# A change to a kernel

A Trainium2 kernel in Tile. Each change is traced through the code before it is run; then its result is given, and at the end why.

## The reference

~~~python
import numpy as np
import jax
import jax.numpy as jnp
def _softmax(x, axis=-1):
    return jax.nn.softmax(x, axis=axis)
def _gelu(x):
    return jax.nn.gelu(x, approximate=True)
def _silu(x):
    return jax.nn.silu(x)
def _sigmoid(x):
    return jax.nn.sigmoid(x)
def _layernorm(x, axis=-1, eps=1e-05):
    m = jnp.mean(x, axis=axis, keepdims=True)
    v = jnp.var(x, axis=axis, keepdims=True)
    return (x - m) / jnp.sqrt(v + eps)
def _scatter_add(tgt, idx, src, axis=0):
    return tgt.at[idx].add(src)
def _segment_sum(src, seg, n):
    return jax.ops.segment_sum(src, seg, n)
kernel_name = 'mk_sandwich_d1_jaxref_r4_4b1031'
def setup_inputs(seed: int=0):
    np.random.seed(seed)
    _w = jnp.asarray
    def _L0_attn_setup():
        import jax, jax.numpy as jnp
        import numpy as np
        EPS = 1e-05
        key = jax.random.key(seed)
        ks = jax.random.split(key, 6)
        B, T, H = (4, 512, 512)
        scale = 2 ** (-2.5) * (6.0 / (H + H)) ** 0.5
        return {'hidden_states': jax.random.normal(ks[0], (B, T, H), dtype=jnp.float32), 'Wi': jax.random.normal(ks[1], (H, H), dtype=jnp.float32) * scale, 'Wf': jax.random.normal(ks[2], (H, H), dtype=jnp.float32) * scale, 'Wg': jax.random.normal(ks[3], (H, H), dtype=jnp.float32) * scale, 'Wo': jax.random.normal(ks[4], (H, H), dtype=jnp.float32) * scale, 'gnorm_w': jnp.ones((H,), dtype=jnp.float32)}
    _L0_attn_in = _L0_attn_setup()
    def _L0_ffn_setup():
        import jax, jax.numpy as jnp
        import numpy as np
        B, S, D, H = (4, 512, 512, 2048)
        def fwht(x):
            orig_shape = x.shape
            n = orig_shape[-1]
            x = x.reshape(-1, n)
            h = 1
            while h < n:
                xb = x.reshape(-1, n // (2 * h), 2, h)
                a = xb[:, :, 0, :]
                b = xb[:, :, 1, :]
                x = jnp.stack([a + b, a - b], axis=2).reshape(-1, n)
                h *= 2
            scale = jnp.asarray(1.0 / np.sqrt(n), dtype=x.dtype)
            return (x * scale).reshape(orig_shape)
        key = jax.random.key(seed)
        kx, k1, k2, k3 = jax.random.split(key, 4)
        x = jax.random.normal(kx, (B, S, D), dtype=jnp.float32)
        W1 = jax.random.normal(k1, (H, D), dtype=jnp.float32) * (1.0 / np.sqrt(D))
        W2 = jax.random.normal(k2, (D, H), dtype=jnp.float32) * (1.0 / np.sqrt(H))
        W3 = jax.random.normal(k3, (H, D), dtype=jnp.float32) * (1.0 / np.sqrt(D))
        return {'x': x, 'W1': W1, 'W2': W2, 'W3': W3}
    _L0_ffn_in = _L0_ffn_setup()
    _d = {'L0_attn_hidden_states': _L0_attn_in['hidden_states'], 'L0_attn_Wi': _L0_attn_in['Wi'], 'L0_attn_Wf': _L0_attn_in['Wf'], 'L0_attn_Wg': _L0_attn_in['Wg'], 'L0_attn_Wo': _L0_attn_in['Wo'], 'L0_attn_gnorm_w': _L0_attn_in['gnorm_w'], 'L0_ffn_W1': _L0_ffn_in['W1'], 'L0_ffn_W2': _L0_ffn_in['W2'], 'L0_ffn_W3': _L0_ffn_in['W3']}
    _x0 = _d['L0_attn_hidden_states']
    _d['L0_attn_hidden_states'] = jax.random.normal(jax.random.fold_in(jax.random.key(seed), 1), (4, 512, 512), dtype=_x0.dtype)
    del _x0
    return _d
def reference(L0_attn_hidden_states, L0_attn_Wi, L0_attn_Wf, L0_attn_Wg, L0_attn_Wo, L0_attn_gnorm_w, L0_ffn_W1, L0_ffn_W2, L0_ffn_W3):
    def _L0_attn_ref(hidden_states, Wi, Wf, Wg, Wo, gnorm_w):
        import jax, jax.numpy as jnp
        import numpy as np
        EPS = 1e-05
        i = jnp.einsum('bth,dh->btd', hidden_states, Wi)
        f = jnp.einsum('bth,dh->btd', hidden_states, Wf)
        g = jnp.einsum('bth,dh->btd', hidden_states, Wg)
        gate = jax.nn.sigmoid(f)
        v = jax.nn.silu(i) * (1.0 - gate)
        def combine(c1, c2):
            a1, b1 = c1
            a2, b2 = c2
            return (a1 * a2, a2 * b1 + b2)
        _, o = jax.lax.associative_scan(combine, (gate, v), axis=1)
        rms = o * jax.lax.rsqrt(jnp.mean(o * o, axis=-1, keepdims=True) + EPS)
        o = rms * gnorm_w * g * jax.nn.sigmoid(g)
        return jnp.einsum('btd,hd->bth', o, Wo)
    def _L0_ffn_ref(x, W1, W2, W3):
        import jax, jax.numpy as jnp
        import numpy as np
        B, S, D, H = (4, 512, 512, 2048)
        def fwht(x):
            orig_shape = x.shape
            n = orig_shape[-1]
            x = x.reshape(-1, n)
            h = 1
            while h < n:
                xb = x.reshape(-1, n // (2 * h), 2, h)
                a = xb[:, :, 0, :]
                b = xb[:, :, 1, :]
                x = jnp.stack([a + b, a - b], axis=2).reshape(-1, n)
                h *= 2
            scale = jnp.asarray(1.0 / np.sqrt(n), dtype=x.dtype)
            return (x * scale).reshape(orig_shape)
        up_gate = jnp.einsum('bsd,hd->bsh', x, W1)
        up_lin = jnp.einsum('bsd,hd->bsh', x, W3)
        hidden = jax.nn.silu(up_gate) * up_lin
        hidden = fwht(hidden)
        out = jnp.einsum('bsh,dh->bsd', hidden, W2)
        return out
    x = L0_attn_hidden_states
    x = x + _layernorm(_L0_attn_ref(_layernorm(x, axis=-1), L0_attn_Wi, L0_attn_Wf, L0_attn_Wg, L0_attn_Wo, L0_attn_gnorm_w), axis=-1)
    x = x + _layernorm(_L0_ffn_ref(_layernorm(x, axis=-1), L0_ffn_W1, L0_ffn_W2, L0_ffn_W3), axis=-1)
    return x
_drawn_inputs = setup_inputs
def setup_inputs(seed=0):
    import zlib
    import numpy as np
    out = dict(_drawn_inputs(seed))
    spreads = {'L0_attn_gnorm_w': (1.0, 0.2)}
    factors = {}
    for name, (base, spread) in spreads.items():
        noise = np.random.default_rng([zlib.crc32(name.encode()), seed]).standard_normal(out[name].shape)
        drawn = base * np.exp(spread * noise) if base else spread * noise
        out[name] = jnp.asarray(drawn.astype(out[name].dtype))
    for name, factor in factors.items():
        out[name] = (out[name] * factor).astype(out[name].dtype)
    return out
~~~

## The kernel

This version passes the check below.

~~~python
from collections import deque
from contextlib import ExitStack
from functools import partial
import concourse.bass as bass
import concourse.tile as tile
from concourse import mybir
from concourse.bass import ts
from concourse.masks import make_identity
from concourse._compat import with_exitstack
F32 = mybir.dt.float32
AF = mybir.ActivationFunctionType
ALU = mybir.AluOpType
P = 128
EPS = 1e-5
A11, A12, A21, A22, S1, S2, S4 = range(7)
S3 = A21
B11, B21, B22, B12, T1, T2, T4 = range(7)
T3 = B12
W2 = 0, 4, 5, 3, 6, 2, 1
ORDER = (
    ("P1", A11, B11, "X", True),
    ("P2", A12, B21, "Y", True),
    ("P6", S2, T2, "X", False),
    ("P5", S1, T1, "Z", True),
    ("P7", S3, T3, "X", False),
    ("P3", S4, B22, "Z", False),
    ("P4", A22, T4, "X", False),
)
@with_exitstack
def kernel_body(
    ctx: ExitStack,
    tc: tile.TileContext,
    x: bass.AP,
    wi: bass.AP,
    wf: bass.AP,
    wg: bass.AP,
    wo: bass.AP,
    gnorm: bass.AP,
    w1: bass.AP,
    w2: bass.AP,
    w3: bass.AP,
    had: bass.AP,
    out: bass.AP,
):
    nc = tc.nc
    B, T, D = x.shape
    FF = w1.shape[1]
    NT = T // P
    ND = D // P
    NF = FF // P
    NJ = NF // 2
    NU = NF // 2
    NS = 2
    H = T // 2
    URGENT, SOON = 400, 200
    assert B == 4 and T == 512 and D == 512
    const = ctx.enter_context(tc.tile_pool(name="const", bufs=1))
    xpool = ctx.enter_context(tc.tile_pool(name="x", bufs=3))
    stream = ctx.enter_context(tc.tile_pool(name="stream", bufs=5))
    stream2 = ctx.enter_context(tc.tile_pool(name="stream2", bufs=4))
    work = ctx.enter_context(tc.tile_pool(name="work", bufs=1))
    small = ctx.enter_context(tc.tile_pool(name="small", bufs=2))
    psum = ctx.enter_context(tc.tile_pool(name="psum", bufs=8, space=bass.MemoryType.PSUM))
    scratch = ctx.enter_context(
        tc.tile_pool(name="scratch", bufs=1, space=bass.MemoryType.DRAM)
    )
    ctx.enter_context(
        tc.manual_schedule(engines={mybir.EngineType.PE, mybir.EngineType.SP})
    )
    def bank(name):
        return psum.tile([P, 2, H], F32, tag="ps", name=name)
    fill = deque()
    def slot():
        if fill:
            make = fill.popleft()
            if make is not None:
                make()
    beside = {}
    acts = deque()
    scaled = deque()
    sums = deque()
    pace = {}
    FULL, SLOW, NONE = (
        {"P2": a, "P7": b, "P3": c}
        for a, b, c in ((1, 1, 3), (0, 1, 1), (0, 0, 0))
    )
    pace.update(FULL)
    def run(products, dense):
        pieces = {0: 1, 2: 1, 3: 1, 5: 1, 6: 1} if dense else {0: 1, 3: 2}
        for k, make in enumerate(products):
            make()
            for _ in range(min(pieces.get(k, 0), len(acts))):
                with behind("copy"):
                    acts.popleft()()
            for other in beside.pop(k, ()):
                other()
            if dense or k in (1, 3, 5, 6):
                slot()
    def flush():
        while fill:
            slot()
    xs = {}
    def load_x(b):
        xs[b] = xpool.tile([P, NT, D], F32, tag="x", name=f"x_{b}")
        for i in range(NT):
            eng = nc.scalar if b == 0 else nc.sync
            last = eng.dma_start(out=xs[b][:, i, :], in_=x[b, ts(i, P), :])
        return last
    saved = {}
    def combine_left(t, eng, steps=(0, 1)):
        if 0 in steps:
            eng.tensor_add(t[:, S1], t[:, A21], t[:, A22])
            eng.tensor_sub(t[:, S2], t[:, S1], t[:, A11])
        if 1 not in steps:
            return
        eng.tensor_sub(t[:, S3], t[:, A11], t[:, A21])
        return eng.tensor_sub(t[:, S4], t[:, A12], t[:, S2])
    def combine_right(t, eng):
        eng.tensor_sub(t[:, T1], t[:, B12], t[:, B11])
        read["T2"] = eng.tensor_sub(t[:, T2], t[:, B22], t[:, T1])
        eng.tensor_sub(t[:, T3], t[:, B22], t[:, B12])
        eng.tensor_sub(t[:, T4], t[:, B21], t[:, T2])
    def kept(key, t):
        name = "_".join(map(str, key))
        saved[key] = scratch.tile([P, 7, H], F32, tag=name, name=f"s_{name}")
        nc.gpsimd.dma_start(out=saved[key], in_=t)
    def stream_tile(key, b, pool=stream):
        return pool.tile([P, 7, H], F32, tag="w", name="_".join(map(str, (*key, b))))
    def again(key, b, pool=stream):
        t = stream_tile(key, b, pool)
        nc.sync.dma_start(out=t, in_=saved[key])
        return t
    def weight(src, name, m, b):
        key = name, m
        if key in saved:
            return again(key, b).rearrange("p s (c f) -> p s c f", c=2)
        t = stream_tile(key, b)
        half = src.shape[1] // 2
        for h in range(2):
            cols = slice(h * half + m * P, h * half + (m + 1) * P)
            nc.sync.dma_start(
                out=t[:, 2 * h : 2 * h + 2].rearrange("p k (c f) -> p (k c) f", c=2),
                in_=src[:, cols].rearrange("(p c) f -> p c f", p=P),
            )
        uncombined.append((key, t))
        return t.rearrange("p s (c f) -> p s c f", c=2)
    uncombined = []
    def combine_weights(n=None, steps=(0, 1)):
        for _ in range(len(uncombined) if n is None else n):
            key, t = uncombined.pop(0)
            read["combined"] = combine_left(t, nc.vector, steps)
            if 1 in steps:
                kept(key, t)
            else:
                uncombined.append((key, t))
    attn_w, ffn_w = {}, {}
    def load_attn_w(b, u):
        if u < 2:
            attn_w[b, u] = weight(wi, "wi", u, b), weight(wf, "wf", u, b)
        else:
            attn_w[b, u] = weight(wg, "wg", 0, b), weight(wg, "wg", 1, b)
    def load_ffn_w(b, m):
        ffn_w[b, m] = weight(w1, "w1", m, b), weight(w3, "w3", m, b)
    h_sb = const.tile([P, P], F32, tag="had", name="had")
    nc.sync.dma_start(out=h_sb, in_=had)
    gn_sb = const.tile([P, ND], F32, tag="gn", name="gn")
    def load_constants():
        nc.gpsimd.dma_start(out=gn_sb, in_=gnorm.rearrange("(c p) -> p c", p=P))
    ident = const.tile([P, P], F32, tag="ident", name="ident")
    make_identity(nc, ident)
    half_t = const.tile([P, 1], F32, tag="half", name="half")
    nc.vector.memset(half_t, 0.5)
    unused_t = const.tile([P, 1], F32, tag="unused", name="unused")
    power_t = const.tile([P, NT], F32, tag="power", name="power")
    nc.vector.memset(power_t, -0.5)
    ones_t = const.tile([P, 1], F32, tag="ones", name="ones")
    nc.vector.memset(ones_t, 1.0)
    read = {}
    def behind(what):
        return tc.issue_after(read[what].ins)
    def inverse_root(mv, eps, name):
        n = mv.shape[1]
        r = small.tile([P, n], F32, tag="rs", name=f"rs_{name}", bufs=8)
        if isinstance(eps, float):
            read["rs"] = nc.vector.tensor_scalar(r, mv[:, :, 1], eps, None, ALU.add)
        else:
            nc.vector.tensor_add(r, mv[:, :, 1], eps)
        read["power"] = nc.gpsimd.tensor_tensor(r, r, power_t[:, 0:n], ALU.pow)
        return r
    xns, xnd = {}, {}
    ON_TENSOR = ("a", 0), ("a", 1)
    def normalize_tiles(b, name, i0, n, later=False):
        if (name, b) not in xns:
            xns[name, b] = work.tile(
                [P, NT, D], F32, tag="wide", name=f"xn_{name}_{b}", bufs=3
            )
        t = xns[name, b]
        st = small.tile([P, n, 6], F32, tag=f"st{n}", name=f"st_{name}_{b}_{i0}")
        mv = small.tile([P, n, 2], F32, tag=f"mv{n}", name=f"mv_{name}_{b}_{i0}")
        for k in range(n):
            nc.vector.bn_stats(st[:, k, :], xs[b][:, i0 + k, :])
            nc.vector.bn_aggr(mv[:, k, :], st[:, k, :])
        r = inverse_root(mv, EPS, f"{name}_{b}_{i0}")
        nb = small.tile([P, n], F32, tag="nb", name=f"nb_{name}_{b}_{i0}", bufs=8)
        def bias():
            read["nb"] = nc.vector.scalar_tensor_tensor(
                nb, mv[:, :, 0], -1.0, r, ALU.mult, ALU.mult
            )
        if later != "bias":
            bias()
        def apply(tiles=range(n)):
            if later == "bias":
                bias()
            for k in tiles:
                x_t, to = xs[b][:, i0 + k, :], t[:, i0 + k, :]
                if (name, b) not in ON_TENSOR:
                    x_t = x_t.rearrange("p (i a c) -> p i c a", c=ND, a=32)
                    to = to.rearrange("p (i c a) -> p i c a", c=ND, a=32)
                read["xn"] = nc.scalar.activation(
                    to, x_t, AF.Identity, bias=nb[:, k : k + 1], scale=r[:, k : k + 1]
                )
            if (name, b) not in ON_TENSOR:
                if (name, b) not in xnd:
                    xnd[name, b] = scratch.tile(
                        [NT, P, D], F32, tag=f"xn_{name}_{b}", name=f"xnd_{name}_{b}"
                    )
                if tiles[-1] == n - 1:
                    nc.gpsimd.dma_start(
                        out=xnd[name, b][i0 : i0 + n].rearrange("t p d -> p t d"),
                        in_=t[:, i0 : i0 + n, :],
                    )
        if later:
            return apply
        apply()
    def normalize_first():
        for i in range(NT):
            with ExitStack() as order:
                if i:
                    order.enter_context(behind("rs" if i == 1 else "nb"))
                apply = normalize_tiles(0, "a", i, 1, "bias")
                if i == NT - 1:
                    return apply
                apply()
            read["xn", i] = read["xn"]
    class OutputNorm:
        def __init__(self, b, y, eps, name):
            self.b, self.y, self.eps, self.name = b, y, eps, name
            self.st = small.tile([P, NT, 2, 6], F32, tag="sto", name=f"st_{name}_{b}")
            self.mv = small.tile([P, NT, 2], F32, tag="mvo", name=f"mv_{name}_{b}")
        def quarter(self, i, j, tiles=(0, 1)):
            for t in tiles:
                nc.vector.bn_stats(
                    self.st[:, 2 * i + t, j, :], self.y[:, i, t, ts(j, H)]
                )
        def half(self, i, then, at_once=False):
            b, mv = self.b, self.mv[:, 2 * i : 2 * i + 2]
            eps = self.eps if isinstance(self.eps, float) else self.eps[b][:, 2 * i : 2 * i + 2]
            name = f"{self.name}_{b}_{i}"
            with tc.high_priority(offset=SOON * i):
                for t in range(2):
                    nc.vector.bn_aggr(mv[:, t, :], self.st[:, 2 * i + t])
                r = inverse_root(mv, eps, name)
                nm = small.tile([P, 2], F32, tag="nb", name=f"nm_{name}", bufs=8)
                self.last = nc.vector.tensor_scalar(nm, mv[:, :, 0], -1.0, None, ALU.mult)
            def residual(t):
                x_t = xs[b][:, 2 * i + t, :]
                nc.vector.scalar_tensor_tensor(
                    x_t, self.y[:, i, t, :], r[:, t : t + 1], x_t, ALU.mult, ALU.add
                )
            def piece(t):
                y_t = self.y[:, i, t, :]
                nc.scalar.activation(y_t, y_t, AF.Identity, bias=nm[:, t : t + 1])
                if at_once and t == 0:
                    return
                for k in range(2) if at_once else (t,):
                    then(partial(residual, k), k)
            for t in range(2):
                if at_once:
                    with tc.high_priority(offset=SOON * i):
                        piece(t)
                else:
                    acts.append(partial(piece, t))
    xts = {}
    def transposes(b, name):
        xn = xns.pop((name, b))
        xt = work.tile([P, 7, 2, H], F32, tag="xt", name=f"xt_{name}_{b}", bufs=2)
        xts[name, b] = xt
        pt = []
        def make(h):
            if h == 0:
                pt.extend(bank(f"pt_{name}_{b}_{c}") for c in range(ND))
            for i in range(2 * h, 2 * h + 2):
                for c in range(ND):
                    nc.tensor.transpose(pt[c][:, h, ts(i % 2, P)], xn[:, i, c::ND], ident)
            with tc.high_priority(offset=URGENT):
                for c in range(ND):
                    to = xt[:, (B11, B12)[h] if c < 2 else (B21, B22)[h], c % 2, :]
                    if c % 2 and (h == 0 or (name, b) == ("a", 0)):
                        read["first"] = nc.scalar.copy(to, pt[c][:, h, :])
                    else:
                        read["xt"] = nc.vector.tensor_copy(to, pt[c][:, h, :])
                if h:
                    combine_right(xt, nc.vector)
        return [partial(make, h) for h in range(2)]
    folds = {}
    def load_fold(b, name, tag="wide"):
        G = T // 64
        if tag == "ht":
            t = [
                work.tile([P, G, P], F32, tag=tag, name=f"fold_{name}_{b}_{h}", bufs=4)
                for h in range(2)
            ]
        else:
            both = work.tile([P, 2, G, P], F32, tag=tag, name=f"fold_{name}_{b}", bufs=3)
            t = [both[:, h] for h in range(2)]
        folds[name, b] = t
        rows = xnd[name, b].rearrange("t p d -> (t p) d")
        for h in range(2):
            for i in range(4):
                nc.sync.dma_start(
                    out=t[h][ts(i, 32)],
                    in_=rows[ts(h, H), ts(i, P)].rearrange("(g q) k -> q g k", q=32),
                )
    def transpose_fold(b, name):
        fold = folds.pop((name, b))
        xt = work.tile([P, 7, 2, H], F32, tag="xt", name=f"xt_{name}_{b}", bufs=2)
        xts[name, b] = xt
        def make(h):
            if h == 2:
                combine_right(xt, nc.vector)
                return
            for c in range(ND):
                to = xt[:, (B11, B12)[h] if c < 2 else (B21, B22)[h], c % 2]
                nc.vector.transpose(
                    to.rearrange("p (g q) -> p g q", q=32), fold[h][:, :, ts(c, 32)]
                )
        return [partial(make, h) for h in range(3)]
    def seven(name, multiply, quarter, done=None, add=False, by_tile=False):
        ps = {}
        def make(what, a, bb, which, first):
            if first:
                ps[which] = bank(f"{which}_{name}")
            multiply(ps[which], a, bb, first)
            split = by_tile and what == "P4"
            q = {"P1": (0, 0), "P5": (1, 1), "P6": (0, 1), "P2": (0, 0), "P7": (1, 1),
                 "P3": (0, 1), "P4": (1, 0)}[what]
            to = quarter(*q)
            with tc.high_priority(offset=URGENT):
                if split:
                    for t in range(2):
                        nc.vector.tensor_add(to[:, t], ps[which][:, t], to[:, t])
                        done(*q, t)
                elif what in ("P2", "P7", "P3") or add:
                    read[what] = nc.vector.tensor_add(to, ps[which], to)
                else:
                    read["copy"] = nc.scalar.copy(to, ps[which])
            if what in ("P2", "P7", "P3", "P4") and done is not None and not split:
                done(*q)
            if what in ("P2", "P7", "P3") and not by_tile:
                while scaled and scaled[0][0] == 0:
                    acts.append(scaled.popleft()[1])
                for entry in scaled:
                    entry[0] -= 1
                for _ in range(min(pace[what], len(sums))):
                    with tc.issue_after(read[what].ins):
                        sums.popleft()()
        return [partial(make, *step) for step in ORDER]
    def project(ws, xt, name, after, dense=False):
        d = work.tile([P, 2, 2, T], F32, tag="d", name=f"d_{name}", bufs=2)
        def multiply(ps, a, bb, first):
            for n, w in enumerate(ws):
                for c in range(2):
                    nc.tensor.matmul(
                        ps[:, n, :], w[:, a, c, :], xt[:, bb, c, :],
                        start=first and n == 0 and c == 0, stop=c == 1,
                        skip_group_check=True,
                    )
        def done(i, j):
            if (i, j) == (1, 0):
                after(d)
        run(seven(name, multiply, lambda i, j: d[:, :, i, ts(j, H)], done), dense)
    def into_left(t, a, b2, c=None):
        to = t[:, 0:4] if c is None else t[:, 0:4, c]
        nc.vector.tensor_mul(
            to.rearrange("p (t k) f -> p k t f", t=2),
            a.rearrange("p k (t f) -> p k t f", t=2),
            b2.rearrange("p k (t f) -> p k t f", t=2),
        )
    os_, ogs, ves = {}, {}, {}
    def attn_unit(b, u, dense=False):
        def gates(d):
            v, gate = d[:, 0], d[:, 1]
            nc.scalar.activation(gate, gate, AF.Tanh, scale=0.5)
            nc.scalar.activation(v, v, AF.Silu)
            nc.vector.scalar_tensor_tensor(v, gate, 1.0, v, ALU.subtract, ALU.mult)
            nc.scalar.activation(gate, gate, AF.Identity, bias=half_t, scale=0.5)
            if u == 0:
                os_[b] = work.tile([P, 2, 2, T], F32, tag="o", name=f"o_{b}")
            def scan(h):
                nc.vector.tensor_tensor_scan(
                    os_[b][:, u, h, :], gate[:, h, :], v[:, h, :], 0.0, ALU.mult, ALU.add
                )
            def second():
                with behind("P7"), tc.high_priority(offset=URGENT):
                    scan(1)
            scan(0)
            beside.setdefault(4, []).append(second)
        def output_gate(d):
            o = os_[b]
            og = work.tile([P, 7, 2, H], F32, tag="og", name=f"og_{b}")
            for m in range(2):
                nc.scalar.activation(d[:, m], d[:, m], AF.Silu)
                with tc.high_priority(offset=SOON if b == 1 else 0):
                    into_left(og, o[:, m], d[:, m], m)
            with tc.high_priority(offset=SOON if b == 1 else 0):
                combine_left(og, nc.vector)
            ogs[b] = og
            def square(m):
                nc.scalar.activation(o[:, m], o[:, m], AF.Square)
                if m:
                    nc.vector.tensor_add(o[:, 0], o[:, 0], o[:, 1])
                    nc.vector.tensor_add(o[:, 0, 0], o[:, 0, 0], o[:, 0, 1])
            acts.insert(1, partial(square, 1))
            acts.appendleft(partial(square, 0))
        project(
            attn_w.pop((b, u)), xts["a", b], f"a_{b}_{u}", gates if u < 2 else output_gate,
            dense,
        )
    def squares(b):
        o = os_.pop(b)
        ss = psum.tile([P, NT], F32, tag="ps", name=f"ss_{b}")
        for i in range(NT):
            nc.tensor.matmul(
                ss[:, i : i + 1], o[:, 0, 0, ts(i, P)], ones_t, start=True, stop=True
            )
        ves[b] = small.tile([P, NT], F32, tag="ve", name=f"ve_{b}")
        nc.vector.tensor_scalar(ves[b], ss, EPS / D, 4 * EPS * EPS, ALU.mult, ALU.add)
    wo_t = {}
    def attn_out(b):
        y = {}
        w = wo_t[0] if b < 3 else [again(("wo", c), b, stream2) for c in range(2)]
        def multiply(ps, a, bb, first):
            og = ogs[b]
            if not y:
                y[0] = work.tile([P, 2, 2, D], F32, tag="wide", name=f"y_{b}", bufs=3)
            for t in range(2):
                for c in range(2):
                    nc.tensor.matmul(
                        ps[:, t, :], og[:, a, c, ts(t, P)], w[c][:, bb, :],
                        start=first and t == 0 and c == 0, stop=c == 1,
                        skip_group_check=True,
                    )
        def done(i, j):
            with tc.high_priority(offset=SOON):
                if (i, j) == (0, 0):
                    y[1] = OutputNorm(b, y[0], ves, "y")
                sums.append(partial(y[1].quarter, i, j))
                def norm(residual, t):
                    sums.append(residual)
                    if t == 0:
                        return
                    def scales():
                        apply = normalize_tiles(b, "f", 2 * i, 2, True)
                        scaled.extend([1, partial(apply, range(t, t + 1))] for t in range(2))
                    sums.append(scales)
                if j == 1 - i:
                    sums.append(partial(y[1].half, i, norm))
        steps = seven(f"y_{b}", multiply, lambda i, j: y[0][:, i, :, ts(j, H)], done)
        return steps[:4] + [partial(squares, b)] + steps[4:]
    hts, outs = {}, {}
    def ffn_unit(b, m, dense=False):
        def hidden(d):
            nc.scalar.activation(d[:, 0], d[:, 0], AF.Silu)
            ht = work.tile([P, 7, H], F32, tag="ht", name=f"ht_{b}_{m}", bufs=4)
            into_left(ht, d[:, 0], d[:, 1])
            combine_left(ht, nc.vector)
            hts[b, m] = ht
        project(ffn_w.pop((b, m)), xts["f", b], f"f_{b}_{m}", hidden, dense)
    down_w = {}
    def load_down_w(b, part):
        for m in range(part * NS, (part + 1) * NS):
            down_w[b, m] = again(("w2", m), b, stream2)
    def ffn_out(b, part):
        ms = range(part * NS, (part + 1) * NS)
        w = {m: down_w.pop((b, m)) for m in ms}
        def multiply(ps, a, bb, first):
            if b not in outs:
                outs[b] = work.tile([P, 2, 2, D], F32, tag="wide", name=f"f_{b}", bufs=3)
            for t in range(2):
                for m in ms:
                    nc.tensor.matmul(
                        ps[:, t, :], hts[b, m][:, a, ts(t, P)], w[m][:, W2[bb], :],
                        start=first and t == 0 and m == ms[0], stop=m == ms[-1],
                        skip_group_check=True,
                    )
        norm = {}
        end = b == B - 1 and ms[-1] == NU - 1
        held = []
        def done(i, j, tile=None):
            if not norm:
                norm[0] = OutputNorm(b, outs[b], EPS, "f")
            def store(residual, t):
                if not end:
                    sums.append(residual)
                    if t:
                        sums.append(partial(stores, range(2 * i, 2 * i + 2)))
                    return
                held.append(residual)
                if len(held) == NT:
                    with tc.issue_after(norm[0].last.ins):
                        for make in held:
                            make()
                    stores(range(NT))
            def stores(tiles):
                for t in tiles:
                    if b < B - 1:
                        eng = nc.gpsimd
                    else:
                        eng = nc.scalar if t == NT - 2 else nc.sync
                    eng.dma_start(out=out[b, ts(t, P), :], in_=xs[b][:, t, :])
            if not end:
                sums.append(partial(norm[0].quarter, i, j))
                if j == 1 - i:
                    sums.append(partial(norm[0].half, i, store))
                return
            with tc.high_priority(offset=SOON * i):
                norm[0].quarter(i, j, (0, 1) if tile is None else (tile,))
            if j == 1 - i and tile != 0:
                norm[0].half(i, store, True)
        return seven(
            f"po_{b}_{part}", multiply, lambda i, j: outs[b][:, i, :, ts(j, H)],
            done if ms[-1] == NU - 1 else None, add=part > 0, by_tile=end,
        )
    def load_wo():
        w = [stream_tile(("wo", c), 0, stream2) for c in range(2)]
        for c in range(2):
            for k, blocks in enumerate(((B11, B12), (B21, B22))):
                row = (2 * k + c) * P
                nc.sync.dma_start(
                    out=w[c][:, blocks[0] : blocks[1] + 1 : blocks[1] - blocks[0]],
                    in_=wo[row : row + P].rearrange("p (n f) -> p n f", n=2),
                )
        return w
    def scale_wo(w, c):
        for k, blocks in enumerate(((B11, B12), (B21, B22))):
            t = w[c][:, blocks[0] : blocks[1] + 1 : blocks[1] - blocks[0]]
            g = gn_sb[:, 2 * k + c : 2 * k + c + 1]
            nc.scalar.activation(t, t, AF.Identity, scale=g)
    def combine_wo(w):
        for c in range(2):
            combine_right(w[c], nc.vector)
            kept(("wo", c), w[c])
    w2_h = scratch.tile([P, NF, D], F32, tag="w2h", name="w2_h")
    w2_rows = w2.rearrange("(r p) f -> p r f", p=P)
    w2_quarters = w2.rearrange("(r u l) f -> l r u f", u=2, l=P // 2)
    HALVES = 4
    w2_p = []
    def chunks(j):
        r = NU * (j // 4) + j // 2 % 2 + 4 * (j % 2)
        return slice(r, r + 3, 2)
    def load_w2(pieces):
        for j in pieces:
            if j in (4, 5):
                t = stream2.tile([P, 3, D], F32, tag="w", name=f"w2p_{j}")
            else:
                t = work.tile([P, 3, D], F32, tag="ht", name=f"w2p_{j}", bufs=4)
            if j >= HALVES:
                for b, r in enumerate((chunks(j).start, chunks(j).start + 2)):
                    nc.sync.dma_start(
                        out=t[ts(b, P // 2), 0:2, :], in_=w2_quarters[:, r, :, :]
                    )
            else:
                rows = w2_rows[:, chunks(j), :]
                for k in ((0, 1), (1, 2)) if j == 0 else ((0, 2),):
                    nc.sync.dma_start(
                        out=t[:, k[0] : k[1], :], in_=rows[:, k[0] : k[1], :]
                    )
            w2_p.append(t)
    def transform_high(j, k):
        p = psum.tile([P, D], F32, tag="ps", name=f"h_{j}_{k}")
        t = w2_p[j]
        nc.tensor.matmul(p, h_sb, t[:, k, :], start=True, stop=True)
        nc.scalar.mul(t[:, k, :], p, 1.0 / FF**0.5)
    def butterfly_u(j):
        t = w2_p[j]
        nc.vector.tensor_add(t[:, 2], t[:, 0], t[:, 1])
        nc.vector.tensor_sub(t[:, 0], t[:, 0], t[:, 1])
    def transform_quarters(j):
        ps = [psum.tile([P, D], F32, tag="ps", name=f"h_{j}_{b}") for b in range(2)]
        t, Q = w2_p[j], P // 2
        for b, u in ((0, 0), (1, 1), (0, 1), (1, 0)):
            nc.tensor.matmul(
                ps[b][ts(u, Q)], h_sb[ts(b, Q), 0:Q], t[ts(b, Q), 0 if u else 2, :],
                start=True, stop=True,
            )
        for b in range(2):
            nc.scalar.mul(t[:, b, :], ps[b], 1.0 / FF**0.5)
    def butterfly_a(g):
        x, y = w2_p[2 * g], w2_p[2 * g + 1]
        nc.vector.tensor_add(x[:, 2], x[:, 0], y[:, 0])
        nc.vector.tensor_sub(y[:, 0], x[:, 0], y[:, 0])
        nc.vector.tensor_add(x[:, 0], x[:, 1], y[:, 1])
        nc.vector.tensor_sub(y[:, 1], x[:, 1], y[:, 1])
    def butterfly_b(g):
        x, y = w2_p[2 * g], w2_p[2 * g + 1]
        nc.vector.tensor_add(x[:, 1], x[:, 2], x[:, 0])
        nc.vector.tensor_sub(x[:, 2], x[:, 2], x[:, 0])
        nc.vector.tensor_sub(y[:, 2], y[:, 0], y[:, 1])
        nc.vector.tensor_add(y[:, 1], y[:, 0], y[:, 1])
        for k, t in enumerate((x, y)):
            nc.gpsimd.dma_start(out=w2_h[:, chunks(2 * g + k), :], in_=t[:, 1:3])
    low_w = {}
    def load_low(p):
        ms = range(p * NS, (p + 1) * NS)
        if p == 1:
            pair = work.tile([P, NS, 7, H], F32, tag="og", name="w2_23")
            tiles = [pair[:, k] for k in range(NS)]
        else:
            tiles = [stream_tile(("w2", m), 0, stream2) for m in ms]
        for n, k in ((1, 4), (0, 0)):
            for m, t in zip(ms, tiles):
                nc.sync.dma_start(
                    out=t[:, k : k + 2].rearrange("p k f -> p (k f)"),
                    in_=w2_h[:, n * NU + m, :],
                )
        for m, t in zip(ms, tiles):
            down_w[0, m] = low_w[m] = t
    def low_pair(p):
        x, y = (low_w[m] for m in range(p * NS, (p + 1) * NS))
        for k, to in ((4, 2), (0, 4)):
            nc.vector.tensor_add(x[:, to : to + 2], x[:, k : k + 2], y[:, k : k + 2])
            nc.vector.tensor_sub(y[:, to : to + 2], x[:, k : k + 2], y[:, k : k + 2])
    def low_tile(m):
        t = low_w[m]
        nc.vector.tensor_add(t[:, W2[B11]], t[:, 4], t[:, 2])
        nc.vector.tensor_sub(t[:, 4:6], t[:, 4:6], t[:, 2:4])
        nc.vector.scalar_tensor_tensor(
            t[:, W2[T2]], t[:, 3], -2.0, t[:, W2[B11]], ALU.mult, ALU.add
        )
        nc.scalar.mul(t[:, W2[T3]], t[:, 3], -2.0)
        nc.vector.tensor_sub(t[:, W2[T4]], t[:, W2[B21]], t[:, W2[T2]])
        nc.vector.tensor_sub(t[:, W2[T1]], t[:, W2[B22]], t[:, W2[T2]])
        kept(("w2", m), t)
    def low_step(k, what, make, at):
        def step():
            with behind(what):
                make(at)
        beside.setdefault(k, []).append(step)
    def warm_up():
        p = psum.tile([P, P], F32, tag="ps", name="warm")
        for _ in range(12):
            nc.tensor.matmul(p, ident, ident, start=True, stop=True)
    def high(j0, j1):
        return [partial(transform_high, j, k) for j in range(j0, j1) for k in range(2)]
    quarters = [partial(transform_quarters, j) for j in range(HALVES, NJ)]
    load_w2(range(0, 1))
    with tc.issue_after(load_x(0).ins):
        nc.scalar.activation(unused_t, half_t, AF.Silu)
    load_w2(range(1, 2))
    load_attn_w(0, 0)
    load_w2(range(2, 4))
    load_attn_w(0, 1)
    load_x(1)
    load_attn_w(0, 2)
    wo_t[0] = load_wo()
    warm_up()
    with tc.high_priority():
        last_tile = normalize_first()
    first, second = transposes(0, "a")
    with behind(("xn", 1)):
        for make in high(0, 1):
            make()
    with behind(("xn", 2)):
        first()
    with tc.high_priority(), behind("first"), behind("xt"):
        last_tile()
    with behind("xn"):
        for make in high(1, 2):
            make()
    later = uncombined[2:]
    del uncombined[2:]
    with behind("xt"):
        combine_weights(2, (0,))
    with behind("power"):
        load_constants()
    def second_half():
        second()
        with behind("T2"):
            combine_weights(2, (1,))
        uncombined.extend(later)
    fill.extend([second_half] + high(2, HALVES) + [None] * 2)
    attn_unit(0, 0, True)
    with behind("P2"):
        combine_weights(2)
        nc.vector.tensor_scalar(gn_sb, gn_sb, -1.0, None, ALU.mult)
        butterfly_a(0)
        butterfly_b(0)
    attn_unit(0, 1)
    with behind("P3"):
        with tc.high_priority(offset=URGENT):
            combine_weights(2)
        with tc.high_priority(offset=SOON):
            apply = [normalize_tiles(1, "a", i, 2, True) for i in (0, 2)]
    load_attn_w(1, 0)
    load_w2(range(HALVES, NJ))
    def behind_copy(*makes):
        with behind("copy"):
            for make in makes:
                make()
    fill.extend(
        [None, partial(behind_copy, *apply)] + transposes(1, "a")
    )
    for k, c in ((0, 0), (2, 1)):
        beside.setdefault(k, []).append(
            partial(behind_copy, partial(scale_wo, wo_t[0], c))
        )
    attn_unit(0, 2)
    load_attn_w(1, 1)
    load_x(2)
    def beside_copies(b, places):
        with behind("P7"):
            late = [normalize_tiles(b, "a", i, 2, True) for i in (0, 2)]
        for t, place in enumerate(places):
            yield place, partial(behind_copy, partial(late[t // 2], range(t % 2, t % 2 + 1)))
    def transpose_beside(b, name, places=((1, "P2"), (4, "P7"), (6, "P3"))):
        def step(make, what):
            with behind(what), tc.high_priority(offset=SOON):
                make()
        for make, (k, what) in zip(transpose_fold(b, name), places):
            beside.setdefault(k, []).append(partial(step, make, what))
    fill.extend([None] * 3 + attn_out(0) + quarters)
    for k, what, make, at in (
        (1, "P2", combine_wo, wo_t[0]),
        (4, "P7", butterfly_a, 1), (5, "P3", butterfly_b, 1),
        (6, "P3", butterfly_u, 4), (6, "P3", butterfly_u, 5),
    ):
        low_step(k, what, make, at)
    attn_unit(1, 0, True)
    for j in (6, 7):
        low_step(1, "P2", butterfly_u, j)
    load_attn_w(1, 2)
    for k, step in beside_copies(2, range(NT)):
        beside.setdefault(k, []).append(step)
    attn_unit(1, 1, True)
    load_fold(2, "a", "ht")
    load_attn_w(2, 0)
    transpose_beside(2, "a")
    pace.update(SLOW)
    attn_unit(1, 2)
    pace.update(FULL)
    pace["P2"] = 0
    load_attn_w(2, 1)
    fill.extend([None] * 3 + attn_out(1))
    for k, what, make, g in (
        (4, "P7", butterfly_a, 2), (5, "P3", butterfly_b, 2), (6, "P3", butterfly_a, 3)
    ):
        low_step(k, what, make, g)
    attn_unit(2, 0, True)
    load_attn_w(2, 2)
    def fold_beside():
        load_fold(0, "f", "ht")
        transpose_beside(0, "f", ((6, "P3"), (7, "P2"), (8, "P7")))
    low_step(1, "P2", butterfly_b, 3)
    beside.setdefault(4, []).append(fold_beside)
    pace.update(FULL)
    attn_unit(2, 1, True)
    load_ffn_w(0, 0)
    load_low(0)
    for k, to in ((7, 1), (8, 4)):
        beside.setdefault(to, []).extend(beside.pop(k))
    pace.update(NONE)
    attn_unit(2, 2)
    pace.update(SLOW)
    with behind("P7"):
        with tc.high_priority(offset=SOON + 100):
            combine_weights(2, (0,))
        with tc.high_priority(offset=SOON):
            combine_weights(2, (1,))
    LOW = {1: (0, "combined", 0), 3: (1, "P2", 2), 5: (2, "P2", 2), 6: (3, "P2", 2)}
    NEXT = (1, "f"), (3, "a"), (3, "f")
    for b in range(B):
        last = b == B - 1
        late = {}
        for m in range(NU):
            if b == 0 and m == 3:
                load_low(1)
            if b == 0 and m == 5:
                load_low(2)
            if m + 1 < NU:
                load_ffn_w(b, m + 1)
            if b == 0 and m == 5:
                load_low(3)
            if b == 0 and m in LOW:
                p, what, k = LOW[m]
                low_step(k, what, low_pair, p)
                for t in range(NS):
                    low_step(k + 1 + t, what, low_tile, NS * p + t)
            if m == 0 and b in (0, 2):
                fill.extend([None] * (4 if b else 2) + attn_out(2 if b == 0 else 3))
            if m and m % NS == 0:
                if last and m == NU - NS:
                    fill.extend([None] * 8)
                fill.extend([None] + ffn_out(b, m // NS - 1))
            if b and m % NS == 1:
                load_down_w(b, m // NS)
            if b == 1 and m == 3:
                load_x(3)
            if b == 1 and m == 4:
                late = dict(beside_copies(3, ((4, 3), (4, 5), (5, 0), (5, 3))))
            for (unit, k), step in late.items():
                if unit == m:
                    beside.setdefault(k, []).append(step)
            if m == 6 and not last:
                load_fold(*NEXT[b])
            if m == NU - 1 and not last:
                transpose_beside(*NEXT[b])
            ffn_unit(b, m)
            pace.update(FULL)
            with behind("P7"), tc.high_priority(offset=SOON):
                combine_weights()
        tail = ffn_out(b, NU // NS - 1)
        if b == 1:
            load_attn_w(3, 0)
            fill.extend([None] + tail)
            for u in range(3):
                if u < 2:
                    load_attn_w(3, u + 1)
                else:
                    load_ffn_w(2, 0)
                    transpose_beside(2, "f")
                if u == 1:
                    load_fold(2, "f", "ht")
                attn_unit(3, u)
        elif not last:
            load_ffn_w(b + 1, 0)
            fill.extend([None] + tail)
        else:
            fill.extend(tail)
            flush()
def kernel(**inputs):
    import numpy as _np
    import concourse.bacc as _bacc
    from concourse.bass_utils import run_bass_kernel_spmd as _run
    had = _np.ones((1, 1), _np.float32)
    while had.shape[0] < P:
        had = _np.block([[had, had], [had, -had]])
    given = {"x": inputs["L0_attn_hidden_states"]}
    for name in ("Wi", "Wf", "Wg", "Wo"):
        given[name] = _np.asarray(inputs[f"L0_attn_{name}"]).T
    given["gnorm"] = inputs["L0_attn_gnorm_w"]
    for name in ("W1", "W2", "W3"):
        given[name] = _np.asarray(inputs[f"L0_ffn_{name}"]).T
    given["had"] = had
    nc = _bacc.Bacc("TRN2", target_bir_lowering=False, num_devices=1)
    arrays, args = {}, []
    for name, a in given.items():
        a = _np.ascontiguousarray(a)
        arrays[f"in_{name}_dram"] = a
        args.append(
            nc.dram_tensor(f"in_{name}_dram", a.shape, mybir.dt.from_np(a.dtype), kind="ExternalInput").ap()
        )
    shape = tuple(inputs["L0_attn_hidden_states"].shape)
    args.append(nc.dram_tensor("out_0_dram", shape, F32, kind="ExternalOutput").ap())
    with tile.TileContext(nc) as tc:
        kernel_body(tc, *args)
    r = _run(nc, [arrays], core_ids=[0])
    return r.results[0]["out_0_dram"]
~~~

## The check

Each version is built for the chip and then run in the instruction-level simulator with its race detector on. The run must end, and the outputs must be finite and agree with the reference within bounds. A version can fail by a data race, a semaphore race, a deadlock, NaN or inf, wrong values, a read of memory that it has not written, or a refusal by the build. The simulator fills memory that was never written with NaN and refuses most reads of bytes that still belong to an earlier tile. Tile gives a tile its slot at its first write; tiles of one tag take their slots in the order in which the code first writes them, while other ready work may be reordered; a deadlock over slots is found when the kernel is built.

## Change 1, to the kernel above

~~~diff
--- before.py
+++ after.py
@@ -728,7 +728,10 @@
                 make()
         for make, (k, what) in zip(transpose_fold(b, name), places):
             beside.setdefault(k, []).append(partial(step, make, what))
-    fill.extend([None] * 3 + attn_out(0) + quarters)
+    y_steps = attn_out(0)
+    fill.extend([None] * 3 + y_steps[:4])
+    fill.extend(quarters[-4:-3] + y_steps[4:6] + quarters[-3:-2] + y_steps[6:])
+    fill.extend(quarters[-2:])
     for k, what, make, at in (
         (1, "P2", combine_wo, wo_t[0]),
         (4, "P7", butterfly_a, 1), (5, "P3", butterfly_b, 1),
@@ -738,6 +741,7 @@
     attn_unit(1, 0, True)
     for j in (6, 7):
         low_step(1, "P2", butterfly_u, j)
+    low_step(6, "P3", butterfly_a, 2)
     load_attn_w(1, 2)
     for k, step in beside_copies(2, range(NT)):
         beside.setdefault(k, []).append(step)
@@ -752,7 +756,7 @@
     load_attn_w(2, 1)
     fill.extend([None] * 3 + attn_out(1))
     for k, what, make, g in (
-        (4, "P7", butterfly_a, 2), (5, "P3", butterfly_b, 2), (6, "P3", butterfly_a, 3)
+        (4, "P7", butterfly_b, 2), (5, "P3", butterfly_a, 3), (6, "P3", butterfly_b, 3)
     ):
         low_step(k, what, make, g)
     attn_unit(2, 0, True)
@@ -760,7 +764,6 @@
     def fold_beside():
         load_fold(0, "f", "ht")
         transpose_beside(0, "f", ((6, "P3"), (7, "P2"), (8, "P7")))
-    low_step(1, "P2", butterfly_b, 3)
     beside.setdefault(4, []).append(fold_beside)
     pace.update(FULL)
     attn_unit(2, 1, True)
~~~

### Trace

1. Hunks in order.
 - Fill list: the quarter transforms 4 to 7 (two `ps` banks each) are interleaved with the eight steps of `attn_out(0)`.
 - `low_step(6, "P3", butterfly_a, 2)` is added to unit (1,1); it touches `w2_p[4]` and `w2_p[5]`.
 - Unit (2,0) now runs `butterfly_b` 2, `butterfly_a` 3 and `butterfly_b` 3 at k = 4, 5, 6.
 - The `butterfly_b` 3 step in unit (2,1) is removed.

2. Slices. `quarters` has NJ - HALVES = 4 entries, so `[-4:-3]`, `[-3:-2]` and `[-2:]` are q4, q5 and q6+q7, with none lost. The length is 3+4+1+2+1+2+2 = 15, as before. Dense units take seven slots each. Unit (1,0) takes three Nones, then P1, P2, P6, P5. Unit (1,1) takes q4, squares, P7, q5, P3, P4, q6. Unit (1,2) takes q7 at k=1. Previously unit (1,1) took squares, P7, P3, P4, q4, q5, q6.

3. Do the butterflies see their data? `butterfly_u` 4 and 5 run at k=6 of (1,0), before q4. `butterfly_u` 6 and 7 run at k=1 of (1,1), before q6. `butterfly_a(2)` at k=6 of (1,1) follows q4 (k=0) and q5 (k=3). `butterfly_a(3)` in (2,0) follows q7 in (1,2). Both stores to `w2_h` precede `load_low(0)`. This order holds.

4. Banks and slots. At q5 the lasting holders are X and Z of y and X and Z of the projection, plus two for q5: six of eight. The banks of q4, `ss` and Y are freed by ACT or DVE work that needs no later matmul. `o_1` (tag `o`, one slot) waits for `squares(0)`, now behind q4, which needs `butterfly_u(4)` on DVE; that add does not depend on the scan, and ready work may pass it. No cycle is shown.

5. Moving y's P7, P3 and P4 also moves when `done` fills `sums`. Does the norm chain of batch 0 still finish before its reader? The reader is `fold_beside`, at k=4 of unit (2,1): `load_fold(0, "f", "ht")` reads all rows of `xnd["f", 0]`. The writer is `nc.gpsimd.dma_start(out=xnd[name, b][i0 : i0 + n]...` inside `apply`, reached through `sums`, `scaled` and `acts`.

6. Old order as a baseline. In (1,1), half 0 runs at slot 2 and half 1 at k=5; in (1,2), P3 runs the first `scales`. In (2,0), its two applies run at k=5 and k=6, and the second `scales` runs at P3. In (2,1), P2 lowers the counts to 0, y's P7 at slot 1 moves them to `acts`, and they pop at k=2 and k=3. The store of tiles 2 and 3 is thus issued one step before the fold.

7. New order, unit (1,1). y P7 at slot 2 runs its quarter. y P3 at slot 4 runs quarter and half 0, so `acts` holds two pieces. k=5 pops one, leaving residual 0 in `sums`; slot 5 (y P4) appends quarter (1,0) and half 1; k=6 pops the second piece. `sums` = [res0, q10, half1, res1, scales0].

8. Unit (1,2), SLOW: P7 pops res0 and P3 pops q10. Unit (2,0), P2 pace 0: P7 pops half1; y1 P2 appends its quarter; P3 pops res1, scales0 and that quarter. `scaled` gets two entries of count 1. Pieces pop at k=5 and k=6, leaving `sums` = [res2, res3, scales1].

9. Unit (2,1), FULL.
 - k=1: P2 lowers the counts to 0 and pops res2; slot y1 P7 moves both applies to `acts` and pops res3.
 - k=2: apply of tile 0; slot y1 P3 pops scales1 and two quarters, so `scaled` holds tiles 2 and 3 at count 1.
 - k=3: apply of tile 1, with the store of rows 0 to 255; slot y1 P4.
 - k=4: P7 only lowers the counts to 0. No act pops at k=4 (`pieces` has no 4), then `fold_beside` runs.

10. At that point `xnd["f", 0]` exists, so no KeyError, but rows 256 to 511 have no store before the fold. `rows[ts(h, H), ts(i, P)]` with h=1 reads exactly those rows. The scratch tile has its own tag, `xn_f_0`, and no earlier writer. The later store is traced after the read, so dependency tracking orders it as a write after a read and cannot supply the data.

11. Ranking: the read of unwritten DRAM scratch by the h=1 fold follows from the Python order, on every schedule. NaN in batch 0's FFN would only be its consequence. The forecast is a read of never-written memory.

Verdict before the run: it reads memory that it has not written, or goes out of bounds (chance of passing: 4 in 100).

### Result

The version produced NaN or inf.

~~~text
NonfiniteError: xnd_f_0_1019 has 32768 nan elements, 100%
~~~

## Trying a fix

Steps 9 and 10 found it. The name `xnd_f_0_1019` is batch 0's scratch tile, and 32768 is 256 rows times 128 columns, one `load_fold` transfer. At 100% NaN it fits the unstored half, h=1, which the fold reads before the store is issued.

~~~diff
--- before.py
+++ after.py
@@ -731,5 +731,5 @@
     y_steps = attn_out(0)
     fill.extend([None] * 3 + y_steps[:4])
-    fill.extend(quarters[-4:-3] + y_steps[4:6] + quarters[-3:-2] + y_steps[6:])
+    fill.extend(quarters[-4:-3] + y_steps[4:] + quarters[-3:-2])
     fill.extend(quarters[-2:])
     for k, what, make, at in (
~~~

Y's P3 and P4 move to k=3 and k=4 of unit (1,1), so project P3 at k=5 pops half 1. `scales1` then pops at k=5 of (2,0), and the last two applies at k=2 and k=3 of (2,1), before the fold. q5 lands at k=5, still ahead of `butterfly_a(2)` at k=6. The count stays 15, with fewer banks held at q5. The remaining risk is a slot conflict or race in the retained earlier butterflies, which the NaN may have hidden. Chance of passing: 88 in 100.

The patched version passed the check.

The run confirms that with y's P3 and P4 at k=3 and k=4 of unit (1,1) the fold's data is stored in time; the patched version was not run on a chip. This cures the fault by restoring the traced order of store and read. It gives up q5's place between y's steps, and keeps q4 ahead of `squares` and the earlier butterflies. No hunk was tested alone. The last store comes only one step before the fold.

## Why change 1 failed

The deciding rule is Tile's: it derives dependencies from traced order, so a load traced before its producer's store cannot receive that store's data.

Before the change nothing but the lengths of the queues protected `fold_beside`: with y's P7, P3 and P4 at slots 1, 2 and 3 of (1,1), the last applies popped at k=2 and k=3 of (2,1), one step ahead of it.

A chip would load whatever that HBM held, so batch 0 would be harmed there too (not run).

The trace in hindsight. Steps 5 to 10 decided it: the `sums`, `scaled` and `acts` queues followed through four units, old order against new. Steps 6, 7, 8 and 10 hold when recounted.

Step 9 is false in "P7 only lowers the counts to 0": that P7 also pops half 0 of batch 1 from `sums`, which queues two pieces in `acts`. The pending applies are untouched, so the finding stands. Step 11 names the right read, but the class in its forecast missed: the run reported NaN in the scratch tile itself, because the simulator fills memory that was never written with NaN.

The runs settle step 4's doubt about a slot cycle through `o_1` and q4: the failing version was built and reached the fold's read, and the patched version passes with q4 still ahead of `squares`. It also keeps the moved butterflies, which bears out their places in step 3, with q5 now at k=5, just ahead of `butterfly_a(2)`.

To carry over. When steps in a shared slot queue are reordered, replay every paced side queue they feed through later units, and check that the last scratch store is traced before the load that reads it, even several units on.
